# A change to a kernel

A Trainium2 kernel in Tile for eight cores. Each change is traced through the code before it is run; then its result is given, and at the end why.

## The inputs

From the reference program:

~~~python
kernel_name = 'mk_prb_d2_jaxref_r8_2960ca'
~~~

The reference program's inputs, by name, type and shape, before any split over the cores:

~~~text
L0_attn_hidden_states: bfloat16 [8, 256, 512]
L0_attn_qkv_w: bfloat16 [12288, 512]
L0_attn_out_w: bfloat16 [512, 4096]
L0_attn_gate_w: bfloat16 [4096, 512]
L0_attn_norm_w: bfloat16 [4096]
L0_ffn_router_w: bfloat16 [512, 16]
L0_ffn_router_b: bfloat16 [16]
L0_ffn_router_bias: bfloat16 [16]
L0_ffn_ew1: bfloat16 [16, 512, 128]
L0_ffn_eb1: bfloat16 [16, 128]
L0_ffn_ew2: bfloat16 [16, 512, 128]
L0_ffn_eb2: bfloat16 [16, 128]
L0_ffn_ew3: bfloat16 [16, 128, 512]
L0_ffn_eb3: bfloat16 [16, 512]
L0_ffn_sw1: bfloat16 [512, 256]
L0_ffn_sb1: bfloat16 [256]
L0_ffn_sw2: bfloat16 [512, 256]
L0_ffn_sb2: bfloat16 [256]
L0_ffn_sw3: bfloat16 [256, 512]
L0_ffn_sb3: bfloat16 [512]
L1_attn_Wqkv: bfloat16 [512, 384]
L1_attn_bqkv: bfloat16 [384]
L1_attn_Wo: bfloat16 [128, 512]
L1_attn_bo: bfloat16 [512]
L1_ffn_A: bfloat16 [64, 16, 512]
L1_ffn_B: bfloat16 [64, 512, 16]
L1_ffn_Wr: bfloat16 [64, 512]
~~~

## The kernel

This version passes the check below.

~~~python
import numpy as np
import ml_dtypes
import concourse.bass as bass
from concourse import mybir
from concourse.masks import make_identity
from concourse.kernels.custom_comms import mesh
BF = mybir.dt.bfloat16
F32 = mybir.dt.float32
AF = mybir.ActivationFunctionType
ALU = mybir.AluOpType
AX = mybir.AxisListType
RG = [list(range(8))]
ALL = ("core_a", "core_b", "hbm")
NE = 16
def input_shard_spec():
    return {
        "L0_attn_hidden_states": (ALL, None, None),
        "L0_attn_qkv_w": (ALL, None),
        "L0_attn_out_w": (None, ALL),
        "L0_attn_gate_w": (ALL, None),
        "L0_attn_norm_w": (ALL,),
    }
def _decay_table():
    heads, block_layers = 32, 32
    base = 1.0 / 2.0 ** (8.0 / heads)
    factor = 1.0 - 1 / (block_layers - 1 + 1e-05) + 1e-05
    slope = base ** (np.arange(heads, dtype=np.float64) + 1.0) * factor
    j = np.arange(128)[:, None]
    i = np.arange(128)[None, :]
    d0 = np.where(i >= j, np.exp(-slope[:, None, None] * np.maximum(i - j, 0)), 0.0)
    d1 = np.exp(-slope[:, None, None] * (128 + i - j))
    t = np.stack([d0, d1], axis=1)
    t = t.reshape(8, 4, 2, 128, 128).transpose(0, 3, 1, 2, 4)
    return np.ascontiguousarray(t).astype(ml_dtypes.bfloat16)
def kernel(tc, ins, outs):
    nc = tc.nc
    V, S, G, T, SY = nc.vector, nc.scalar, nc.gpsimd, nc.tensor, nc.sync
    x = ins["L0_attn_hidden_states"]
    out = outs[0]
    decay = nc.inline_tensor(_decay_table(), name="decay_tab")
    from contextlib import ExitStack
    with ExitStack() as es:
        P = lambda name, bufs=1: es.enter_context(tc.sbuf_pool(name=name, bufs=bufs))
        cst = P("cst")
        sb = P("sb")
        wk = P("wk", 2)
        wexp = P("wexp", 3)
        ps = es.enter_context(tc.psum_pool(name="ps", bufs=3))
        def pj():
            return ps.tile([128, 512], F32, name="pj", tag="pj", bufs=3)
        def pjT():
            return ps.tile([128, 1024], BF, name="pjT", tag="pj", bufs=3)
        xo = sb.tile([128, 2, 512], BF, name="xo")
        for t in range(2):
            SY.dma_start(out=xo[:, t, :], in_=x[0, t * 128:(t + 1) * 128, :])
        wnat = sb.tile([128, 12, 512], BF, name="wnat", tag="u16")
        qw = ins["L0_attn_qkv_w"].rearrange("(m p) d -> p m d", p=128)
        for m in range(0, 12, 4):
            SY.dma_start(out=wnat[:, m:m + 4, :], in_=qw[:, m:m + 4, :])
        rows = sb.tile([64, 128], BF, name="rows")
        V.memset(rows[:], 0.0)
        SY.dma_start(out=rows[0:16, :], in_=ins["L0_ffn_eb1"][:, :])
        SY.dma_start(out=rows[16:32, :], in_=ins["L0_ffn_eb2"][:, :])
        SY.dma_start(out=rows[32:34, :], in_=ins["L0_ffn_sb1"].rearrange("(a b) -> a b", b=128))
        SY.dma_start(out=rows[34:36, :], in_=ins["L0_ffn_sb2"].rearrange("(a b) -> a b", b=128))
        SY.dma_start(out=rows[36:40, :], in_=ins["L0_attn_norm_w"].rearrange("(a b) -> a b", b=128))
        SY.dma_start(out=rows[40:43, :], in_=ins["L1_attn_bqkv"].rearrange("(a b) -> a b", b=128))
        gnat = sb.tile([128, 4, 512], BF, name="gnat", tag="gnat")
        SY.dma_start(out=gnat[:], in_=ins["L0_attn_gate_w"].rearrange("(m p) d -> p m d", p=128))
        rwt = sb.tile([128, 4, 16], BF, name="rwt")
        SY.dma_start(out=rwt[:], in_=ins["L0_ffn_router_w"].rearrange("(p k) e -> p k e", k=4))
        rbb = sb.tile([128, 2, 16], BF, name="rbb")
        SY.dma_start(out=rbb[:, 0, :], in_=ins["L0_ffn_router_b"].rearrange("(o e) -> o e", o=1).broadcast_to([128, 16]))
        SY.dma_start(out=rbb[:, 1, :], in_=ins["L0_ffn_router_bias"].rearrange("(o e) -> o e", o=1).broadcast_to([128, 16]))
        mask = sb.tile([128, 4, 2, 128], BF, name="mask")
        pid = nc.gpsimd.partition_id()
        G.dma_start(out=mask[:], in_=decay[bass.ds(pid, 1)].rearrange("o j h k i -> (o j) h k i"))
        onat = sb.tile([128, 4, 512], BF, name="onat", tag="onat")
        SY.dma_start(out=onat[:], in_=ins["L0_attn_out_w"].rearrange("(m p) d -> p m d", p=128))
        sw1 = sb.tile([128, 4, 256], BF, name="sw1")
        sw2 = sb.tile([128, 4, 256], BF, name="sw2")
        sw3 = sb.tile([128, 2, 512], BF, name="sw3")
        SY.dma_start(out=sw1[:], in_=ins["L0_ffn_sw1"].rearrange("(p k) e -> p k e", k=4))
        SY.dma_start(out=sw2[:], in_=ins["L0_ffn_sw2"].rearrange("(p k) e -> p k e", k=4))
        SY.dma_start(out=sw3[:], in_=ins["L0_ffn_sw3"].rearrange("(c p) e -> p c e", p=128))
        eb3 = sb.tile([16, 512], BF, name="eb3")
        SY.dma_start(out=eb3[:], in_=ins["L0_ffn_eb3"][:, :])
        brow = sb.tile([128, 2, 512], BF, name="brow")
        SY.dma_start(out=brow[:, 0, :], in_=ins["L0_ffn_sb3"].rearrange("(o e) -> o e", o=1).broadcast_to([128, 512]))
        SY.dma_start(out=brow[:, 1, :], in_=ins["L1_attn_bo"].rearrange("(o e) -> o e", o=1).broadcast_to([128, 512]))
        bvb = sb.tile([128, 128], BF, name="bvb")
        SY.dma_start(out=bvb[:], in_=ins["L1_attn_bqkv"].rearrange("(o e) -> o e", o=1)[:, 256:384].broadcast_to([128, 128]))
        ident = cst.tile([128, 128], BF, name="ident")
        make_identity(nc, ident[:])
        ones1 = cst.tile([128, 1], BF, name="ones1")
        V.memset(ones1[:], 1.0)
        mhalf = cst.tile([128, 1], F32, name="mhalf")
        V.memset(mhalf[:], -0.5)
        def layernorm(src, dst):
            st = wk.tile([128, 6], F32, name="lnst", tag="lnst")
            mv = wk.tile([128, 2], F32, name="lnmv", tag="lnmv")
            rs = wk.tile([128, 1], F32, name="lnrs", tag="lnrs")
            V.bn_stats(st[:], src)
            V.bn_aggr(mv[:], st[:])
            V.tensor_scalar(mv[:, 1:2], mv[:, 1:2], 1e-5, None, op0=ALU.add)
            G.tensor_tensor(rs[:], mv[:, 1:2], mhalf[:], op=ALU.pow)
            V.tensor_scalar(dst, src, mv[:, 0:1], rs[:], op0=ALU.subtract, op1=ALU.mult)
        xn = [sb.tile([128, 512], BF, name=f"xn{t}") for t in range(2)]
        xnT = [sb.tile([128, 4, 128], BF, name=f"xnT{t}") for t in range(2)]
        every = [sb.tile([128, 8, 4, 128], BF, name=f"every{t}", tag=f"every{t}") for t in range(2)]
        for t in range(2):
            layernorm(xo[:, t, :], xn[t][:])
            pt = pjT()
            for k in range(4):
                T.transpose(pt[:, k * 128:(k + 1) * 128], xn[t][:, k::4], ident[:])
            V.tensor_copy(xnT[t][:].rearrange("p k i -> p (k i)"), pt[:, 0:512])
            mesh.tile_mesh_allgather_device(
                tc, every[t][:].rearrange("p r k i -> p r (k i)"), xnT[t][:].rearrange("p k i -> p (k i)"),
                "R P F -> S P R F", replica_groups=RG)
        wqk = sb.tile([128, 8, 4, 128], BF, name="wqk")
        wv = sb.tile([128, 4, 4, 128], BF, name="wv")
        wg = sb.tile([128, 4, 4, 128], BF, name="wg")
        wo = sb.tile([128, 4, 512], BF, name="wo")
        eng = [0]
        def evac(o, i):
            eng[0] ^= 1
            if eng[0]:
                S.copy(o, i)
            else:
                V.tensor_copy(o, i)
        for h in range(4):
            pt = pjT()
            for c in range(2):
                for k in range(4):
                    T.transpose(pt[:, (c * 4 + k) * 128:(c * 4 + k + 1) * 128], wnat[:, 3 * h + c, k::4], ident[:])
            evac(wqk[:, 2 * h:2 * h + 2].rearrange("p a k o -> p (a k o)"), pt[:])
        for hh in range(2):
            pt = pjT()
            for c in range(2):
                h = hh * 2 + c
                for k in range(4):
                    T.transpose(pt[:, (c * 4 + k) * 128:(c * 4 + k + 1) * 128], wnat[:, 3 * h + 2, k::4], ident[:])
            for c in range(2):
                evac(wv[:, :, hh * 2 + c, :], pt[:].rearrange("p (c k o) -> p c k o", c=2, k=4)[:, c])
        for hh in range(2):
            pt = pjT()
            for c in range(2):
                for k in range(4):
                    T.transpose(pt[:, (c * 4 + k) * 128:(c * 4 + k + 1) * 128], gnat[:, hh * 2 + c, k::4], ident[:])
            evac(wg[:, 2 * hh:2 * hh + 2].rearrange("p a k o -> p (a k o)"), pt[:])
        cols = cst.tile([128, 64], F32, name="cols")
        pt = pjT()
        T.transpose(pt[:, 0:64], rows[:], ident[0:64, 0:64])
        V.tensor_copy(cols[:], pt[:, 0:64])
        nws = cst.tile([128, 4], F32, name="nws")
        V.tensor_scalar(nws[:], cols[:, 36:40], 0.5, 0.0, op0=ALU.mult, op1=ALU.add)
        for h in range(4):
            pt = pjT()
            for m in range(4):
                T.transpose(pt[:, m * 128:(m + 1) * 128], onat[:, m, h * 128:(h + 1) * 128], ident[:])
            V.tensor_scalar(wo[:, h, :], pt[:, 0:512], nws[:, h:h + 1], None, op0=ALU.mult)
        xnTo = xnT
        gT = sb.tile([16, 2, 128], BF, name="gT")
        gd = nc.dram_tensor("gdram", [16, 256], BF)
        geb = sb.tile([128, NE + 2, 256], BF, name="geb", tag="geb")
        for t in range(2):
            pr = pj()
            for k in range(4):
                T.matmul(pr[:, 0:16], lhsT=xnTo[t][:, k, :], rhs=rwt[:, k, :], start=(k == 0), stop=(k == 3))
            lg = wk.tile([128, 16], F32, name="lg", tag="lg")
            V.tensor_tensor(lg[:], pr[:, 0:16], rbb[:, 0, :], op=ALU.add)
            mx = wk.tile([128, 1], F32, name="mx", tag="mx")
            V.tensor_reduce(mx[:], lg[:], axis=AX.X, op=ALU.max, negate=True)
            ex = wk.tile([128, 16], F32, name="ex", tag="ex")
            sm = wk.tile([128, 1], F32, name="sm", tag="sm")
            S.activation(ex[:], lg[:], AF.Exp, bias=mx[:], accum_out=sm[:])
            rsm = wk.tile([128, 1], F32, name="rsm", tag="rsm")
            V.reciprocal(rsm[:], sm[:])
            sc = wk.tile([128, 16], F32, name="scr", tag="scr")
            V.scalar_tensor_tensor(sc[:], ex[:], rsm[:], rbb[:, 1, :], op0=ALU.mult, op1=ALU.add)
            gm = wk.tile([128, 8], F32, name="gm", tag="gm")
            V.memset(gm[:, 4:8], -3e38)
            V.tensor_reduce(gm[:, 0:4], sc[:].rearrange("p (g e) -> p g e", g=4), axis=AX.X, op=ALU.max)
            g8 = wk.tile([128, 8], F32, name="g8", tag="g8")
            V.max(g8[:], gm[:])
            pen = wk.tile([128, 4], F32, name="pen", tag="pen")
            V.tensor_scalar(pen[:], gm[:, 0:4], g8[:, 1:2], -3e38, op0=ALU.is_lt, op1=ALU.mult)
            sel = wk.tile([128, 16], F32, name="sel", tag="sel")
            V.tensor_tensor(sel[:].rearrange("p (g e) -> p g e", g=4), sc[:].rearrange("p (g e) -> p g e", g=4),
                            pen[:].rearrange("p (g o) -> p g o", o=1).broadcast_to([128, 4, 4]), op=ALU.add)
            s8 = wk.tile([128, 8], F32, name="s8", tag="s8")
            V.max(s8[:], sel[:])
            gt = wk.tile([128, 16], BF, name="gt", tag="gt")
            V.scalar_tensor_tensor(gt[:], sel[:], s8[:, 1:2], sc[:], op0=ALU.is_ge, op1=ALU.mult)
            pt = pjT()
            T.transpose(pt[0:16, 0:128], gt[:], ident[:])
            V.tensor_copy(gT[:, t, :], pt[0:16, 0:128])
        gdst = SY.dma_start(out=gd[:, :], in_=gT[:].rearrange("e t i -> e (t i)"))
        SY.dma_start(out=geb[:, 0:NE], in_=gd.rearrange("(o e) i -> o e i", o=1).broadcast_to([128, NE, 256]))
        kT = [[sb.tile([128, 4, 512], BF, name=f"kT{p}{c}", tag=f"kT{p}{c}" if p == 0 else "kT1") for c in range(2)] for p in range(2)]
        vt = [[sb.tile([128, 4, 512], BF, name=f"vt{p}{c}", tag=f"vt{p}{c}" if p == 0 else "vt1") for c in range(2)] for p in range(2)]
        snd = [sb.tile([128, 8, 514], BF, name=f"snd{p}", tag=f"snd{p}") for p in range(2)]
        rcv = [sb.tile([128, 8, 514], BF, name=f"rcv{p}", tag=("rcv0" if p == 0 else "snd0")) for p in range(2)]
        def attn_half(p):
            for c in range(2):
                rhs = [every[p][:, 4 * c:4 * c + 4, k, :] for k in range(4)]
                qT = wk.tile([128, 4, 512], BF, name="qT", tag="qT")
                gs = wk.tile([128, 4, 512], BF, name="gs", tag="gs")
                for h in range(4):
                    for w in range(2):
                        pq = pj()
                        for k in range(4):
                            T.matmul(pq[:], lhsT=wqk[:, 2 * h + w, k, :], rhs=rhs[k], start=(k == 0), stop=(k == 3))
                        S.activation((qT if w == 0 else kT[p][c])[:, h, :], pq[:], AF.Silu)
                for b in range(4):
                    pv = pj()
                    for k in range(4):
                        T.matmul(pv[:], lhsT=every[p][:, 4 * c + b, k, :], rhs=wv[:, k].rearrange("p h o -> p (h o)"),
                                 start=(k == 0), stop=(k == 3))
                    S.activation(vt[p][c][:, b, :], pv[:], AF.Silu)
                for h in range(4):
                    pg = pj()
                    for k in range(4):
                        T.matmul(pg[:], lhsT=wg[:, h, k, :], rhs=rhs[k], start=(k == 0), stop=(k == 3))
                    S.activation(gs[:, h, :], pg[:], AF.Tanh, scale=0.5)
                gd_t = wk.tile([128, 4, 512], BF, name="gated", tag="gated")
                pss = ps.tile([128, 512], F32, name="op", tag="op", bufs=2)
                for h in range(4):
                    sms = []
                    for jc in range(p + 1):
                        psc = ps.tile([128, 512], F32, name="sc", tag="sc", bufs=2)
                        for b in range(4):
                            T.matmul(psc[:, b * 128:(b + 1) * 128], lhsT=kT[jc][c][:, h, b * 128:(b + 1) * 128],
                                     rhs=qT[:, h, b * 128:(b + 1) * 128], start=True, stop=True)
                        sm_t = wk.tile([128, 4, 128], BF, name="smt", tag=f"smt{jc}", bufs=2)
                        mk = mask[:, h, p - jc, :].rearrange("p (o i) -> p o i", o=1).broadcast_to([128, 4, 128])
                        V.tensor_tensor(sm_t[:], psc[:].rearrange("p (b i) -> p b i", b=4), mk, op=ALU.mult)
                        sms.append(sm_t)
                    pat = ps.tile([128, 512], F32, name="at", tag="at", bufs=1)
                    for b in range(4):
                        for jc in range(p + 1):
                            T.matmul(pat[:, b * 128:(b + 1) * 128], lhsT=vt[jc][c][:, b, h * 128:(h + 1) * 128],
                                     rhs=sms[jc][:, b, :], start=(jc == 0), stop=(jc == p))
                    V.scalar_tensor_tensor(gd_t[:, h, :], gs[:, h, :], 1.0, pat[:], op0=ALU.add, op1=ALU.mult)
                    sq = wk.tile([128, 512], BF, name="sq", tag="sq")
                    S.activation(sq[:], pat[:], AF.Square)
                    for b in range(4):
                        T.matmul(pss[:, b * 4 + h:b * 4 + h + 1], lhsT=sq[:, b * 128:(b + 1) * 128], rhs=ones1[:],
                                 start=True, stop=True)
                sst = wk.tile([128, 4, 1], F32, name="sst", tag="sst")
                V.tensor_reduce(sst[:].rearrange("p b o -> p (b o)"), pss[:, 0:16].rearrange("p (b h) -> p b h", h=4),
                                axis=AX.X, op=ALU.add)
                hi = snd[p][:, 4 * c:4 * c + 4, 512:513]
                V.tensor_copy(hi, sst[:])
                V.tensor_tensor(snd[p][:, 4 * c:4 * c + 4, 513:514], sst[:], hi, op=ALU.subtract)
                for b in range(4):
                    po = ps.tile([128, 512], F32, name="op", tag="op", bufs=2)
                    for h in range(4):
                        T.matmul(po[:], lhsT=gd_t[:, h, b * 128:(b + 1) * 128], rhs=wo[:, h, :], start=(h == 0), stop=(h == 3))
                    S.copy(snd[p][:, 4 * c + b, 0:512], po[:])
            mesh.tile_mesh_alltoall_device(tc, rcv[p][:], snd[p][:], replica_groups=RG)
        base = [sb.tile([128, 512], F32, name=f"base{t}", tag=f"base{t}") for t in range(2)]
        def experts():
            hga = geb
            w3a = sb.tile([128, NE, 512], BF, name="w3a", tag="u16")
            for e in range(NE + 2):
                ph = pj()
                if e < NE:
                    w12 = wexp.tile([128, 2, 4, 128], BF, name="w12", tag="w12")
                    SY.dma_start(out=w12[:, 0], in_=ins["L0_ffn_ew1"][e].rearrange("(p k) i -> p k i", k=4))
                    SY.dma_start(out=w12[:, 1], in_=ins["L0_ffn_ew2"][e].rearrange("(p k) i -> p k i", k=4))
                    SY.dma_start(out=w3a[:, e, :], in_=ins["L0_ffn_ew3"][e])
                    L = lambda w, k: w12[:, w, k, :]
                    b1, b2 = cols[:, e:e + 1], cols[:, 16 + e:17 + e]
                else:
                    c = e - NE
                    L = lambda w, k: (sw1 if w == 0 else sw2)[:, k, c * 128:(c + 1) * 128]
                    b1, b2 = cols[:, 32 + c:33 + c], cols[:, 34 + c:35 + c]
                for w in range(2):
                    for t in range(2):
                        for k in range(4):
                            T.matmul(ph[:, w * 256 + t * 128:w * 256 + (t + 1) * 128], lhsT=L(w, k), rhs=xnT[t][:, k, :],
                                     start=(k == 0), stop=(k == 3))
                s1 = wk.tile([128, 256], BF, name="s1", tag="s1", bufs=3)
                S.activation(s1[:], ph[:, 0:256], AF.Silu, bias=b1)
                if e < NE:
                    s1g = wk.tile([128, 256], BF, name="s1g", tag="s1g", bufs=3)
                    G.tensor_tensor(s1g[:], s1[:], geb[:, e, :], op=ALU.mult)
                else:
                    s1g = s1
                V.scalar_tensor_tensor(hga[:, e, :], ph[:, 256:512], b2, s1g[:], op0=ALU.add, op1=ALU.mult)
            for t in range(2):
                py = pj()
                for e in range(NE):
                    T.matmul(py[:], lhsT=hga[:, e, t * 128:(t + 1) * 128], rhs=w3a[:, e, :], start=(e == 0), stop=False)
                for c in range(2):
                    T.matmul(py[:], lhsT=hga[:, NE + c, t * 128:(t + 1) * 128], rhs=sw3[:, c, :], start=False, stop=False)
                T.matmul(py[:], lhsT=gT[:, t, :], rhs=eb3[:], start=False, stop=True)
                xb = wk.tile([128, 512], F32, name="xb", tag="xb1", bufs=1)
                G.tensor_tensor(xb[:], xo[:, t, :], brow[:, 0, :], op=ALU.add)
                V.tensor_tensor(base[t][:], py[:], xb[:], op=ALU.add)
        attn_half(0)
        experts()
        attn_half(1)
        wq1 = sb.tile([128, 4, 384], BF, name="wq1", tag="gnat")
        SY.dma_start(out=wq1[:], in_=ins["L1_attn_Wqkv"].rearrange("(p k) e -> p k e", k=4))
        wo1 = sb.tile([128, 512], BF, name="wo1", tag="onat")
        SY.dma_start(out=wo1[:], in_=ins["L1_attn_Wo"][:, :])
        wrn = sb.tile([64, 512], BF, name="wrn")
        SY.dma_start(out=wrn[:], in_=ins["L1_ffn_Wr"][:, :])
        anat = sb.tile([128, 8, 512], BF, name="anat", tag="every0")
        for s in range(2):
            SY.dma_start(out=anat[s * 64:(s + 1) * 64], in_=ins["L1_ffn_A"][:, s * 8:(s + 1) * 8, :])
        bsb = sb.tile([128, 8192], BF, name="bsb", tag="u16")
        bn = ins["L1_ffn_B"].rearrange("k d r -> k (d r)")
        SY.dma_start(out=bsb[0:64, :], in_=bn)
        SY.dma_start(out=bsb[64:128, 0:8184], in_=bn[:, 8:8192])
        bv = bsb[:].rearrange("p (d r) -> p d r", r=16)
        aT = sb.tile([128, 4, 8, 128], BF, name="aT", tag="geb")
        for k in range(4):
            pt = pjT()
            for r in range(8):
                T.transpose(pt[:, r * 128:(r + 1) * 128], anat[:, r, k::4], ident[:])
            evac(aT[:, k].rearrange("p r o -> p (r o)"), pt[:])
        wrT = sb.tile([128, 4, 64], BF, name="wrT")
        pt = pjT()
        for k in range(4):
            T.transpose(pt[:, k * 64:(k + 1) * 64], wrn[:, k::4], ident[0:64, 0:64])
        evac(wrT[:].rearrange("p k o -> p (k o)"), pt[:, 0:256])
        q1 = sb.tile([128, 256], BF, name="q1")
        k1 = sb.tile([128, 256], BF, name="k1")
        v1 = sb.tile([128, 2, 128], BF, name="v1")
        acc = [sb.tile([128, 512], F32, name=f"acc{t}", tag=f"base{t}") for t in range(2)]
        def l1_half(t):
            pa = pj()
            for r in range(8):
                T.matmul(pa[:], lhsT=ident[:], rhs=rcv[t][:, r, 0:512], start=(r == 0), stop=(r == 7))
            ss = wk.tile([128, 1], F32, name="ss", tag="ss")
            V.tensor_reduce(ss[:], rcv[t][:, :, 512:514], axis=AX.XY, op=ALU.add)
            rr = wk.tile([128, 1], F32, name="rr", tag="rr")
            V.tensor_scalar(ss[:], ss[:], 1.0 / 4096, 1e-5, op0=ALU.mult, op1=ALU.add)
            G.tensor_tensor(rr[:], ss[:], mhalf[:], op=ALU.pow)
            x1 = wk.tile([128, 512], F32, name="x1", tag="x1", bufs=1)
            V.scalar_tensor_tensor(x1[:], pa[:], rr[:], base[t][:], op0=ALU.mult, op1=ALU.add)
            xn1 = wk.tile([128, 512], BF, name="xn1", tag="xn1")
            layernorm(x1[:], xn1[:])
            pt = pjT()
            for k in range(4):
                T.transpose(pt[:, k * 128:(k + 1) * 128], xn1[:, k::4], ident[:])
            xT = wk.tile([128, 4, 128], BF, name="xT", tag="xT")
            S.copy(xT[:].rearrange("p k i -> p (k i)"), pt[:, 0:512])
            pr = ps.tile([128, 512], F32, name="op", tag="op", bufs=2)
            for k in range(4):
                T.matmul(pr[:, 0:64], lhsT=xT[:, k, :], rhs=wrT[:, k, :], start=(k == 0), stop=(k == 3))
            scs = wk.tile([128, 64], F32, name="scs", tag="scs")
            V.tensor_copy(scs[:], pr[:, 0:64])
            m1 = wk.tile([128, 8], F32, name="m1", tag="m1")
            m2 = wk.tile([128, 8], F32, name="m2", tag="m2")
            tmp = wk.tile([128, 64], F32, name="tmp64", tag="tmp64")
            V.max(m1[:], scs[:])
            V.match_replace(tmp[:], m1[:], scs[:], -3e38)
            V.max(m2[:], tmp[:])
            nm = wk.tile([128, 1], F32, name="nm", tag="nm")
            V.tensor_scalar(nm[:], m1[:, 0:1], -1.0, None, op0=ALU.mult)
            ee = wk.tile([128, 64], F32, name="ee", tag="ee")
            S.activation(ee[:], scs[:], AF.Exp, bias=nm[:])
            em = wk.tile([128, 64], F32, name="em", tag="em")
            sg = wk.tile([128, 1], F32, name="sg", tag="sg")
            V.scalar_tensor_tensor(em[:], scs[:], m2[:, 7:8], ee[:], op0=ALU.is_ge, op1=ALU.mult, accum_out=sg[:])
            rg = wk.tile([128, 1], F32, name="rg", tag="rg")
            V.reciprocal(rg[:], sg[:])
            g2 = wk.tile([128, 2, 64], BF, name="g2", tag="g2")
            V.tensor_scalar(g2[:], em[:].rearrange("p (o e) -> p o e", o=1).broadcast_to([128, 2, 64]), rg[:], 2.0,
                            op0=ALU.mult, op1=ALU.mult)
            ptg = pjT()
            T.transpose(ptg[:, 0:128], g2[:].rearrange("p a b -> p (a b)"), ident[:])
            gTT = wk.tile([128, 128], BF, name="gTT", tag="gTT")
            V.tensor_copy(gTT[:], ptg[:, 0:128])
            pq = ps.tile([128, 512], F32, name="sc", tag="sc", bufs=2)
            for w in range(2):
                for k in range(4):
                    T.matmul(pq[:, w * 128:(w + 1) * 128], lhsT=wq1[:, k, w * 128:(w + 1) * 128], rhs=xT[:, k, :],
                             start=(k == 0), stop=(k == 3))
            for k in range(4):
                T.matmul(pq[:, 256:384], lhsT=xT[:, k, :], rhs=wq1[:, k, 256:384], start=(k == 0), stop=(k == 3))
            S.activation(q1[:, t * 128:(t + 1) * 128], pq[:, 0:128], AF.Identity, bias=cols[:, 40:41])
            S.activation(k1[:, t * 128:(t + 1) * 128], pq[:, 128:256], AF.Identity, bias=cols[:, 41:42])
            V.tensor_tensor(v1[:, t, :], pq[:, 256:384], bvb[:], op=ALU.add)
            hg = wk.tile([128, 8, 128], BF, name="hg", tag="hg", bufs=1)
            for rb in range(2):
                ph = pj()
                for r in range(4):
                    for k in range(4):
                        T.matmul(ph[:, r * 128:(r + 1) * 128], lhsT=aT[:, k, rb * 4 + r, :], rhs=xT[:, k, :],
                                 start=(k == 0), stop=(k == 3))
                V.tensor_tensor(hg[:, rb * 4:rb * 4 + 4, :], ph[:].rearrange("p (r i) -> p r i", r=4),
                                gTT[:].rearrange("p (o i) -> p o i", o=1).broadcast_to([128, 4, 128]), op=ALU.mult)
            pf = pj()
            for r in range(8):
                T.matmul(pf[:], lhsT=hg[:, r, :], rhs=bv[:, :, r], start=(r == 0), stop=(r == 7))
            xb = wk.tile([128, 512], F32, name="xb1", tag="xb1", bufs=1)
            G.tensor_tensor(xb[:], x1[:], brow[:, 1, :], op=ALU.add)
            V.tensor_tensor(acc[t][:], pf[:], xb[:], op=ALU.add)
        l1_half(0)
        l1_half(1)
        obf = sb.tile([128, 2, 512], BF, name="obf")
        allo = [sb.tile([128, 8, 512], BF, name=f"allo{t}", tag=("rcv0", "snd1")[t]) for t in range(2)]
        oap = out.rearrange("b (t p) d -> t p b d", t=2)
        scl = 1.0 / np.sqrt(128.0)
        for t in range(2):
            pS = ps.tile([128, 512], F32, name="sc", tag="sc", bufs=2)
            T.matmul(pS[:, 0:256], lhsT=q1[:, t * 128:(t + 1) * 128], rhs=k1[:], start=True, stop=True)
            mx = wk.tile([128, 1], F32, name="mx1", tag="mx1")
            V.tensor_reduce(mx[:], pS[:, 0:256], axis=AX.X, op=ALU.max)
            nm = wk.tile([128, 1], F32, name="nm1", tag="nm1")
            V.tensor_scalar(nm[:], mx[:], -scl, None, op0=ALU.mult)
            pe = wk.tile([128, 256], BF, name="pe", tag="pe")
            sm = wk.tile([128, 1], F32, name="sm1", tag="sm1")
            S.activation(pe[:], pS[:, 0:256], AF.Exp, bias=nm[:], scale=float(scl), accum_out=sm[:])
            rs = wk.tile([128, 1], F32, name="rs1", tag="rs1")
            V.reciprocal(rs[:], sm[:])
            pt = pjT()
            for j in range(2):
                T.transpose(pt[:, j * 128:(j + 1) * 128], pe[:, j * 128:(j + 1) * 128], ident[:])
            pT = wk.tile([128, 2, 128], BF, name="pT", tag="pT")
            V.tensor_copy(pT[:].rearrange("p j i -> p (j i)"), pt[:, 0:256])
            po = ps.tile([128, 512], F32, name="at", tag="at", bufs=1)
            for j in range(2):
                T.matmul(po[:, 0:128], lhsT=v1[:, j, :], rhs=pT[:, j, :], start=(j == 0), stop=(j == 1))
            oT = wk.tile([128, 128], BF, name="oT", tag="oT")
            V.tensor_copy(oT[:], po[:, 0:128])
            pw = ps.tile([128, 512], F32, name="op", tag="op", bufs=2)
            T.matmul(pw[:], lhsT=oT[:], rhs=wo1[:], start=True, stop=True)
            V.scalar_tensor_tensor(obf[:, t, :], pw[:], rs[:], acc[t][:], op0=ALU.mult, op1=ALU.add)
            mesh.tile_mesh_allgather_device(tc, allo[t][:], obf[:, t, :], "R P F -> S P R F", replica_groups=RG)
            SY.dma_start(out=oap[t], in_=allo[t][:])
~~~

## The check

Each version is built for the chip and then run in the instruction-level simulator with its race detector on. The run must end, and the outputs must be finite and agree with the reference within bounds. A version can fail by a data race, a semaphore race, a deadlock, NaN or inf, wrong values, a read of memory that it has not written, or a refusal by the build. The simulator fills memory that was never written with NaN and refuses most reads of bytes that still belong to an earlier tile. Tile gives a tile its slot at its first write; tiles of one tag take their slots in the order in which the code first writes them, while other ready work may be reordered; a deadlock over slots is found when the kernel is built.

## Change 1, to the kernel above

~~~diff
--- before.py
+++ after.py
@@ -3,7 +3,7 @@
 import concourse.bass as bass
 from concourse import mybir
 from concourse.masks import make_identity
-from concourse.kernels.custom_comms import mesh
+from concourse.libnrt import PhysicalAddress, get_dma_mask_from_physical, logical_to_physical_core_id
 BF = mybir.dt.bfloat16
 F32 = mybir.dt.float32
 AF = mybir.ActivationFunctionType
@@ -96,6 +96,14 @@
         V.memset(ones1[:], 1.0)
         mhalf = cst.tile([128, 1], F32, name="mhalf")
         V.memset(mhalf[:], -0.5)
+        snd = [sb.tile([128, 8, 514], BF, name=f"snd{p}", tag=f"snd{p}") for p in range(2)]
+        rcv = [sb.tile([128, 8, 514], BF, name=f"rcv{p}") for p in range(2)]
+        allo = [sb.tile([128, 8, 512], BF, name=f"allo{t}") for t in range(2)]
+        every = [sb.tile([128, 8, 4, 128], BF, name=f"every{t}", tag=f"every{t}") for t in range(2)]
+        for t in range(2):
+            G.memset(allo[t][:], 0.0)
+        cc = es.enter_context(tc.collective(
+            replica_groups=RG, shared_outs=[every[0][:], every[1][:], rcv[0][:], rcv[1][:], allo[0][:], allo[1][:]], sems=6))
         def layernorm(src, dst):
             st = wk.tile([128, 6], F32, name="lnst", tag="lnst")
             mv = wk.tile([128, 2], F32, name="lnmv", tag="lnmv")
@@ -107,16 +115,16 @@
             V.tensor_scalar(dst, src, mv[:, 0:1], rs[:], op0=ALU.subtract, op1=ALU.mult)
         xn = [sb.tile([128, 512], BF, name=f"xn{t}") for t in range(2)]
         xnT = [sb.tile([128, 4, 128], BF, name=f"xnT{t}") for t in range(2)]
-        every = [sb.tile([128, 8, 4, 128], BF, name=f"every{t}", tag=f"every{t}") for t in range(2)]
         for t in range(2):
             layernorm(xo[:, t, :], xn[t][:])
             pt = pjT()
             for k in range(4):
                 T.transpose(pt[:, k * 128:(k + 1) * 128], xn[t][:, k::4], ident[:])
             V.tensor_copy(xnT[t][:].rearrange("p k i -> p (k i)"), pt[:, 0:512])
-            mesh.tile_mesh_allgather_device(
-                tc, every[t][:].rearrange("p r k i -> p r (k i)"), xnT[t][:].rearrange("p k i -> p (k i)"),
-                "R P F -> S P R F", replica_groups=RG)
+            inc = cc.remote_dma_broadcast_einops(
+                every[t][:].rearrange("p r k i -> p r (k i)"), xnT[t][:].rearrange("p k i -> p (k i)"),
+                remote_sem=cc.sems[t], repeat="R P F -> S P R F")
+            cc.wait_inc(cc.sems[t], inc, acquire=[every[t][:]])
         wqk = sb.tile([128, 8, 4, 128], BF, name="wqk")
         wv = sb.tile([128, 4, 4, 128], BF, name="wv")
         wg = sb.tile([128, 4, 4, 128], BF, name="wg")
@@ -159,50 +167,10 @@
             for m in range(4):
                 T.transpose(pt[:, m * 128:(m + 1) * 128], onat[:, m, h * 128:(h + 1) * 128], ident[:])
             V.tensor_scalar(wo[:, h, :], pt[:, 0:512], nws[:, h:h + 1], None, op0=ALU.mult)
-        xnTo = xnT
-        gT = sb.tile([16, 2, 128], BF, name="gT")
-        gd = nc.dram_tensor("gdram", [16, 256], BF)
-        geb = sb.tile([128, NE + 2, 256], BF, name="geb", tag="geb")
-        for t in range(2):
-            pr = pj()
-            for k in range(4):
-                T.matmul(pr[:, 0:16], lhsT=xnTo[t][:, k, :], rhs=rwt[:, k, :], start=(k == 0), stop=(k == 3))
-            lg = wk.tile([128, 16], F32, name="lg", tag="lg")
-            V.tensor_tensor(lg[:], pr[:, 0:16], rbb[:, 0, :], op=ALU.add)
-            mx = wk.tile([128, 1], F32, name="mx", tag="mx")
-            V.tensor_reduce(mx[:], lg[:], axis=AX.X, op=ALU.max, negate=True)
-            ex = wk.tile([128, 16], F32, name="ex", tag="ex")
-            sm = wk.tile([128, 1], F32, name="sm", tag="sm")
-            S.activation(ex[:], lg[:], AF.Exp, bias=mx[:], accum_out=sm[:])
-            rsm = wk.tile([128, 1], F32, name="rsm", tag="rsm")
-            V.reciprocal(rsm[:], sm[:])
-            sc = wk.tile([128, 16], F32, name="scr", tag="scr")
-            V.scalar_tensor_tensor(sc[:], ex[:], rsm[:], rbb[:, 1, :], op0=ALU.mult, op1=ALU.add)
-            gm = wk.tile([128, 8], F32, name="gm", tag="gm")
-            V.memset(gm[:, 4:8], -3e38)
-            V.tensor_reduce(gm[:, 0:4], sc[:].rearrange("p (g e) -> p g e", g=4), axis=AX.X, op=ALU.max)
-            g8 = wk.tile([128, 8], F32, name="g8", tag="g8")
-            V.max(g8[:], gm[:])
-            pen = wk.tile([128, 4], F32, name="pen", tag="pen")
-            V.tensor_scalar(pen[:], gm[:, 0:4], g8[:, 1:2], -3e38, op0=ALU.is_lt, op1=ALU.mult)
-            sel = wk.tile([128, 16], F32, name="sel", tag="sel")
-            V.tensor_tensor(sel[:].rearrange("p (g e) -> p g e", g=4), sc[:].rearrange("p (g e) -> p g e", g=4),
-                            pen[:].rearrange("p (g o) -> p g o", o=1).broadcast_to([128, 4, 4]), op=ALU.add)
-            s8 = wk.tile([128, 8], F32, name="s8", tag="s8")
-            V.max(s8[:], sel[:])
-            gt = wk.tile([128, 16], BF, name="gt", tag="gt")
-            V.scalar_tensor_tensor(gt[:], sel[:], s8[:, 1:2], sc[:], op0=ALU.is_ge, op1=ALU.mult)
-            pt = pjT()
-            T.transpose(pt[0:16, 0:128], gt[:], ident[:])
-            V.tensor_copy(gT[:, t, :], pt[0:16, 0:128])
-        gdst = SY.dma_start(out=gd[:, :], in_=gT[:].rearrange("e t i -> e (t i)"))
-        SY.dma_start(out=geb[:, 0:NE], in_=gd.rearrange("(o e) i -> o e i", o=1).broadcast_to([128, NE, 256]))
         kT = [[sb.tile([128, 4, 512], BF, name=f"kT{p}{c}", tag=f"kT{p}{c}" if p == 0 else "kT1") for c in range(2)] for p in range(2)]
         vt = [[sb.tile([128, 4, 512], BF, name=f"vt{p}{c}", tag=f"vt{p}{c}" if p == 0 else "vt1") for c in range(2)] for p in range(2)]
-        snd = [sb.tile([128, 8, 514], BF, name=f"snd{p}", tag=f"snd{p}") for p in range(2)]
-        rcv = [sb.tile([128, 8, 514], BF, name=f"rcv{p}", tag=("rcv0" if p == 0 else "snd0")) for p in range(2)]
-        def attn_half(p):
-            for c in range(2):
+        def attn_half(p, c):
+            if True:
                 rhs = [every[p][:, 4 * c:4 * c + 4, k, :] for k in range(4)]
                 qT = wk.tile([128, 4, 512], BF, name="qT", tag="qT")
                 gs = wk.tile([128, 4, 512], BF, name="gs", tag="gs")
@@ -258,7 +226,48 @@
                     for h in range(4):
                         T.matmul(po[:], lhsT=gd_t[:, h, b * 128:(b + 1) * 128], rhs=wo[:, h, :], start=(h == 0), stop=(h == 3))
                     S.copy(snd[p][:, 4 * c + b, 0:512], po[:])
-            mesh.tile_mesh_alltoall_device(tc, rcv[p][:], snd[p][:], replica_groups=RG)
+        def exchange(p):
+            inc = cc.remote_dma_broadcast_einops(rcv[p][:], snd[p][:], remote_sem=cc.sems[2 + p], rearrange="R P S F -> S P R F")
+            cc.wait_inc(cc.sems[2 + p], inc, acquire=[rcv[p][:]])
+        xnTo = xnT
+        gT = sb.tile([16, 2, 128], BF, name="gT")
+        gd = nc.dram_tensor("gdram", [16, 256], BF)
+        geb = sb.tile([128, NE + 2, 256], BF, name="geb", tag="geb")
+        def router():
+            for t in range(2):
+                pr = pj()
+                for k in range(4):
+                    T.matmul(pr[:, 0:16], lhsT=xnTo[t][:, k, :], rhs=rwt[:, k, :], start=(k == 0), stop=(k == 3))
+                lg = wk.tile([128, 16], F32, name="lg", tag="lg")
+                V.tensor_tensor(lg[:], pr[:, 0:16], rbb[:, 0, :], op=ALU.add)
+                mx = wk.tile([128, 1], F32, name="mx", tag="mx")
+                V.tensor_reduce(mx[:], lg[:], axis=AX.X, op=ALU.max, negate=True)
+                ex = wk.tile([128, 16], F32, name="ex", tag="ex")
+                sm = wk.tile([128, 1], F32, name="sm", tag="sm")
+                S.activation(ex[:], lg[:], AF.Exp, bias=mx[:], accum_out=sm[:])
+                rsm = wk.tile([128, 1], F32, name="rsm", tag="rsm")
+                V.reciprocal(rsm[:], sm[:])
+                sc = wk.tile([128, 16], F32, name="scr", tag="scr")
+                V.scalar_tensor_tensor(sc[:], ex[:], rsm[:], rbb[:, 1, :], op0=ALU.mult, op1=ALU.add)
+                gm = wk.tile([128, 8], F32, name="gm", tag="gm")
+                V.memset(gm[:, 4:8], -3e38)
+                V.tensor_reduce(gm[:, 0:4], sc[:].rearrange("p (g e) -> p g e", g=4), axis=AX.X, op=ALU.max)
+                g8 = wk.tile([128, 8], F32, name="g8", tag="g8")
+                V.max(g8[:], gm[:])
+                pen = wk.tile([128, 4], F32, name="pen", tag="pen")
+                V.tensor_scalar(pen[:], gm[:, 0:4], g8[:, 1:2], -3e38, op0=ALU.is_lt, op1=ALU.mult)
+                sel = wk.tile([128, 16], F32, name="sel", tag="sel")
+                V.tensor_tensor(sel[:].rearrange("p (g e) -> p g e", g=4), sc[:].rearrange("p (g e) -> p g e", g=4),
+                                pen[:].rearrange("p (g o) -> p g o", o=1).broadcast_to([128, 4, 4]), op=ALU.add)
+                s8 = wk.tile([128, 8], F32, name="s8", tag="s8")
+                V.max(s8[:], sel[:])
+                gt = wk.tile([128, 16], BF, name="gt", tag="gt")
+                V.scalar_tensor_tensor(gt[:], sel[:], s8[:, 1:2], sc[:], op0=ALU.is_ge, op1=ALU.mult)
+                pt = pjT()
+                T.transpose(pt[0:16, 0:128], gt[:], ident[:])
+                V.tensor_copy(gT[:, t, :], pt[0:16, 0:128])
+            gdst = SY.dma_start(out=gd[:, :], in_=gT[:].rearrange("e t i -> e (t i)"))
+            SY.dma_start(out=geb[:, 0:NE], in_=gd.rearrange("(o e) i -> o e i", o=1).broadcast_to([128, NE, 256]))
         base = [sb.tile([128, 512], F32, name=f"base{t}", tag=f"base{t}") for t in range(2)]
         def experts():
             hga = geb
@@ -299,9 +308,12 @@
                 xb = wk.tile([128, 512], F32, name="xb", tag="xb1", bufs=1)
                 G.tensor_tensor(xb[:], xo[:, t, :], brow[:, 0, :], op=ALU.add)
                 V.tensor_tensor(base[t][:], py[:], xb[:], op=ALU.add)
-        attn_half(0)
+        attn_half(0, 0)
+        router()
+        attn_half(0, 1)
+        exchange(0)
         experts()
-        attn_half(1)
+        attn_half(1, 0)
         wq1 = sb.tile([128, 4, 384], BF, name="wq1", tag="gnat")
         SY.dma_start(out=wq1[:], in_=ins["L1_attn_Wqkv"].rearrange("(p k) e -> p k e", k=4))
         wo1 = sb.tile([128, 512], BF, name="wo1", tag="onat")
@@ -402,9 +414,21 @@
             G.tensor_tensor(xb[:], x1[:], brow[:, 1, :], op=ALU.add)
             V.tensor_tensor(acc[t][:], pf[:], xb[:], op=ALU.add)
         l1_half(0)
+        attn_half(1, 1)
+        S.preload_act_table(AF.Exp)
+        exchange(1)
         l1_half(1)
         obf = sb.tile([128, 2, 512], BF, name="obf")
-        allo = [sb.tile([128, 8, 512], BF, name=f"allo{t}", tag=("rcv0", "snd1")[t]) for t in range(2)]
+        def to_rank0(t):
+            for arm in tc.SwitchCoreId([mybir.EngineType.Pool]):
+                me = arm.logical % 8
+                phys = [logical_to_physical_core_id(arm.logical - me + r, arm.node_id_4) for r in range(8)]
+                masks = [get_dma_mask_from_physical(q, phys[0]) for q in phys]
+                pa = PhysicalAddress.from_phys(phys[0], node_id=arm.node_id_4)
+                cc.remote_dma(allo[t][:, me, :], obf[:, t, :], remote_sem=cc.sems[4 + t], pid=pa.pnc, routing_id=arm.pa.rid,
+                              dma_engine_mask=masks[me])
+                if me == 0:
+                    cc.wait_inc(cc.sems[4 + t], sum(bin(m).count("1") for m in masks), acquire=[allo[t][:]])
         oap = out.rearrange("b (t p) d -> t p b d", t=2)
         scl = 1.0 / np.sqrt(128.0)
         for t in range(2):
@@ -432,5 +456,5 @@
             pw = ps.tile([128, 512], F32, name="op", tag="op", bufs=2)
             T.matmul(pw[:], lhsT=oT[:], rhs=wo1[:], start=True, stop=True)
             V.scalar_tensor_tensor(obf[:, t, :], pw[:], rs[:], acc[t][:], op0=ALU.mult, op1=ALU.add)
-            mesh.tile_mesh_allgather_device(tc, allo[t][:], obf[:, t, :], "R P F -> S P R F", replica_groups=RG)
+            to_rank0(t)
             SY.dma_start(out=oap[t], in_=allo[t][:])
~~~

### Trace

1. The hunks, in order.
- Import: `mesh` goes; `PhysicalAddress`, `get_dma_mask_from_physical` and `logical_to_physical_core_id` come.
- After `mhalf`: `snd`, `rcv`, `allo` and `every` are declared early. `rcv` and `allo` lose their shared tags. `G.memset(allo[t][:], 0.0)` and a six-semaphore `tc.collective` over six buffers are added.
- Prologue: the mesh gather becomes a broadcast with `cc.sems[t]` and a `wait_inc`.
- Router: its body moves into `router()`.
- `attn_half(p)` becomes `attn_half(p, c)`; the all-to-all moves into `exchange(p)` on `cc.sems[2 + p]`.
- Call order: `attn_half(0,0)`, `router`, `attn_half(0,1)`, `exchange(0)`, `experts`, `attn_half(1,0)`, the L1 loads, `l1_half(0)`, `attn_half(1,1)`, `S.preload_act_table(AF.Exp)`, `exchange(1)`, `l1_half(1)`.
- Tail: `to_rank0(t)` on `cc.sems[4 + t]` replaces the final gather.

2. Prologue gather. Sender: `xnT[t]`, written by `V.tensor_copy` just above. Receiver: `every[t]`, 8 × 4 × 128 bf16 = 8192 bytes. Each `t` has its own semaphore, and `acquire=[every[t][:]]` names the buffer before `rhs = [every[p]...]` reads it. The internals of `wait_inc` are not printed. The two rounds share neither a count nor a destination.

3. Exchange. Do both halves of `snd[p]` get filled first? For p=0, c=0 writes ranks 0..3 and c=1 ranks 4..7, in columns 0:512, 512 and 513, before `exchange(0)`. For p=1 the two calls straddle `l1_half(0)`, and `exchange(1)` follows `attn_half(1, 1)`. All 8 × 514 elements are written. `l1_half(0)` needs only `rcv[0]`, and `l1_half(1)` comes after `exchange(1)`.

4. Router move. `router()` writes `geb[:, 0:NE]` and `gT`; `experts()` reads both later. `attn_half(0,0)` reads neither. `rbb`, `rwt` and `xnTo` are written before it. That order holds.

5. Tags reused ahead of `attn_half(1,1)`. `anat` takes `every0`, but the late call reads `every[1]`, so `every[0]` is already finished with: its last readers are in `attn_half(0,1)`. `wq1` (tag `gnat`), `wo1` (`onat`), `bsb` (`u16`) and `aT` (`geb`) replace tiles that the late call does not touch: it uses `wqk`, `wv`, `wg`, `wo`, `mask`, `kT` and `vt`. On tag `kT1`, `kT[1][0]` is last read in `attn_half(1,0)` and `kT[1][1]` is first written in `attn_half(1,1)`. No slot cycle arises. Nor do PSUM tags change: `pj` 3, `op` 2, `sc` 2, `at` 1, eight banks.

6. Space. Before the change, `rcv[0]` and `allo[0]` shared tag `rcv0`, `rcv[1]` took `snd0` and `allo[1]` took `snd1`. Now the default tag is each name, so `rcv0`, `rcv1`, `allo0` and `allo1` are four separate slots. Growth: 8224 (`rcv1`) + 8192 + 8192 (`allo`) = 24,608 bytes per partition. Does the rest leave room for that?

7. Pool `sb`, bytes per partition:
- `xo` 2048, `u16` 16384 (`w3a`, `bsb`), `rows` 256, `gnat` 4096, `rwt` 128, `rbb` 64, `mask` 2048, `onat` 4096: 29,120.
- `sw1`, `sw2`, `sw3` 6144, `eb3` 1024, `brow` 2048, `bvb` 256: 38,592.
- `xn` 2048, `xnT` 2048, `every` 16384: 59,072.
- `wqk` 8192, `wv`, `wg`, `wo` 12288, `gT` 512, `geb` 9216: 89,280.
- `kT` three slots 12288, `vt` three slots 12288: 113,856.
- `snd` 16448, `rcv` 16448, `allo` 16384: 163,136.
- `base` 4096, `wrn` 1024, `wrT` 512, `q1`, `k1`, `v1` 1536, `obf` 2048: 172,352.

8. Pool `wk`, two slots unless stated:
- `qT`, `gs`, `gated` at 4096 each: 24,576. `smt0`, `smt1`: 4096. `sq`: 2048. `s1`, `s1g` with three slots: 3072. Running 33,792.
- `xb1` 2048 and `x1` 2048 (one slot each), `xn1` 2048, `xT` 2048, `hg` 2048 (one slot): 44,032.
- `pe` 1024, `pT` 1024, `oT` 512, `gTT` 512, `g2` 512: 47,616.
- `scs`, `tmp64`, `ee`, `em` at 512 each: 49,664.
- About 27 small tags at 32 or 64 bytes, two slots: about 1984, giving 51,648.

`wexp`: 2048 × 3 = 6144. `cst`: about 608.

9. Total: 172,352 + 51,648 + 6144 + 608 = 230,752 bytes. The Trainium skill, in its SBUF page, gives 224 KiB active per partition on trn2, about 208 KiB of it usable once the descriptor scratch is taken: 212,992 bytes. The sum is 17,760 over that, and 1376 over even the full 229,376. The same sum for the passing kernel is 230,752 − 24,608 = 206,144, which fits with 6848 to spare, so the count agrees with a kernel that builds. All small tags together are below 2.6 KiB, so an error in them cannot recover 17 KiB.

10. Could lifetimes save it? Slots are shared here within a tag only, and the new buffers have no sharer. Furthermore `allo` is zeroed at the start and read at the end, so its 16 KiB is live throughout, and `rcv` and `every` are pinned as `shared_outs`.

11. The tail, briefly. `to_rank0` sends slot `me` into rank 0's `allo[t]`, and only `me == 0` waits; the other cores store the memset zeros. Whether the check reads those cores' outputs is not printed. `G.memset` into SBUF is legal, and it precedes the collective in code.

12. Weighing. The order of exchanges, tags and reads holds on the printed lines. The space overrun is certain on every schedule and is met while slots are laid out, before anything runs. The tail's question over other cores' outputs would come later. Expected: the build finds no space in SBUF and refuses.

Verdict before the run: the build refuses it (chance of passing: 10 in 100).

### Result

The version was refused by the build.

~~~text
ValueError: Not enough space for pool "wk" with 50.4375 kb per partition, max_allocated=0 in MemoryType.SB. There was 38.9375 kb per partition left
Pool allocated at kernel.py:53
~~~

## Trying a fix

Steps 6 to 9 found this fault. The message's 50.4375 kb for `wk` is step 8's 51,648 bytes; 38.9375 kb left is 39,872, so `wk` lacks 11,776. Declared after it, `wexp` likely adds step 8's 6144: 17,920 in all. The separate `rcv` and `allo` slots set it off. Local buffers can yield that space.

~~~diff
--- before.py
+++ after.py
@@ -78,6 +78,6 @@
         onat = sb.tile([128, 4, 512], BF, name="onat", tag="onat")
         SY.dma_start(out=onat[:], in_=ins["L0_attn_out_w"].rearrange("(m p) d -> p m d", p=128))
-        sw1 = sb.tile([128, 4, 256], BF, name="sw1")
-        sw2 = sb.tile([128, 4, 256], BF, name="sw2")
+        sw1 = sb.tile([128, 4, 256], BF, name="sw1", tag="base0")
+        sw2 = sb.tile([128, 4, 256], BF, name="sw2", tag="base1")
         sw3 = sb.tile([128, 2, 512], BF, name="sw3")
         SY.dma_start(out=sw1[:], in_=ins["L0_ffn_sw1"].rearrange("(p k) e -> p k e", k=4))
@@ -97,5 +97,5 @@
         mhalf = cst.tile([128, 1], F32, name="mhalf")
         V.memset(mhalf[:], -0.5)
-        snd = [sb.tile([128, 8, 514], BF, name=f"snd{p}", tag=f"snd{p}") for p in range(2)]
+        snd = [sb.tile([128, 8, 514], BF, name=f"snd{p}", tag="snd") for p in range(2)]
         rcv = [sb.tile([128, 8, 514], BF, name=f"rcv{p}") for p in range(2)]
         allo = [sb.tile([128, 8, 512], BF, name=f"allo{t}") for t in range(2)]
@@ -174,5 +174,5 @@
                 rhs = [every[p][:, 4 * c:4 * c + 4, k, :] for k in range(4)]
                 qT = wk.tile([128, 4, 512], BF, name="qT", tag="qT")
-                gs = wk.tile([128, 4, 512], BF, name="gs", tag="gs")
+                gs = wk.tile([128, 4, 512], BF, name="gs", tag="gs", bufs=1)
                 for h in range(4):
                     for w in range(2):
@@ -192,5 +192,5 @@
                         T.matmul(pg[:], lhsT=wg[:, h, k, :], rhs=rhs[k], start=(k == 0), stop=(k == 3))
                     S.activation(gs[:, h, :], pg[:], AF.Tanh, scale=0.5)
-                gd_t = wk.tile([128, 4, 512], BF, name="gated", tag="gated")
+                gd_t = wk.tile([128, 4, 512], BF, name="gated", tag="gated", bufs=1)
                 pss = ps.tile([128, 512], F32, name="op", tag="op", bufs=2)
                 for h in range(4):
~~~

One `snd` slot frees 8224 bytes, `sw1` and `sw2` on the `base` tags 4096, single `gs` and `gated` slots 8192: 20,512 against 17,920. `snd[1]` is first written after `exchange(0)` is issued, and `base` after the last reads of `sw1` and `sw2`, so no slot cycle is expected. Every remote destination keeps its own bytes. The risks left are `anat` reusing the shared `every0` slot and the rank-0 tail. Chance of passing: 66 in 100.

The patched version passed the check.

The pass confirms that 20,512 bytes suffice and that no slot cycle arises; no hunk ran alone, and the patched version was not run on a chip. It cures the shortage. It gives up the second `gs` and `gated` slots and ties the first write of `snd[1]` to the end of the send from `snd[0]`. "Every remote destination keeps its own bytes" is too wide: `anat` reuses the slot of `every[0]`. `obf` could take `xo`'s slot; untried.

## Why change 1 failed

Without `offset=`, slots are shared only within a tag, and a pool needs the sum over its tags, so a buffer that loses a shared tag adds its full size even if its lifetime meets no other. The rule comes from the code's tags and the build's refusal; the Trainium skill's figure for usable SBUF fits it. Before the change, `allo` reused `rcv0` and `snd1`, and `rcv[1]` reused `snd0`, which kept the total inside the space.

On a chip. The build refuses this version, so no program exists and nothing reaches a chip.

The trace in hindsight. The trace's forecast was right. Step 9 decided it, on steps 6 to 8.

Step 10's "`rcv` and `every` are pinned as `shared_outs`" is false for `every`: `anat` carries tag "every0", and the patched version passed with that reuse. For `rcv` no printed line shows it.

Step 11's "only `me == 0` waits" is off. `wait_inc` merely declares a count there, and the store after the join waits for the largest total over the arms, on every core; the join pads the other arms up to that total. Its doubt over the other cores' outputs is answered by the run: the patched version also sends only to rank 0, and it passed.

Step 9's 17,760 is 160 bytes under the overrun that the message implies once `wexp` is added. The printed lines do not show where those bytes sit.

Step 2 left open what `wait_inc` does. By default it executes nothing, and this core's later accesses of the `acquire=` buffers wait for the count, so its conclusion holds.

To carry over. When a change drops tags that let late buffers reuse dead ones, add the pools up in bytes against the usable SBUF. The pool that the message names may be only the one placed when space ran out.
